# A change to a kernel

A Trainium2 kernel in raw Bass. Each change is traced through the code before it is run; then its result is given, and at the end why.

## The kernel

This version passes the check below. Parts that the changes do not touch are left out, as marked.

~~~python
from contextlib import ExitStack
import concourse.bass as bass
from concourse import mybir
F32 = mybir.dt.float32
I32 = mybir.dt.int32
BF16 = mybir.dt.bfloat16
F16 = mybir.dt.float16
F32R = mybir.dt.float32r
ALU = mybir.AluOpType
ACT = mybir.ActivationFunctionType
AX = mybir.AxisListType
ds = bass.ds
P = 128
N, D = 6250, 256
NT = -(-N // P)
NP = NT * P
# ... lines 17 to 26 left out
GW = GT * P
HW = GW // 2
U = 4
S = 4
SU = S * U
AHEAD = SU - U
V = 8
LAYERS = 5
# ... lines 35 to 40 left out
START = 1
TW = D + 4
AW = HEADS + HX
TRI = 3 * HEADS
GAW = AW + TRI // 2
def chunks_of(edges):
    most = (edges + NT * (P - 1)) // P
    return -(-most // SU) * SU
NC1 = chunks_of(E1)
NC2 = chunks_of(E2)
FIRST_A, CUTS_A, DVE_A, DVE_C = 160, (48, 176), 27, 24
# ... lines 52 to 58 stand in the diff
KEYS = NT + HK
LQ = -(-(-(-(E1 - HW_N * E1 // NT) // P) + 1) // SU) * SU
LIGHT = (LQ - 1) * P
HEAVY = E1 - LIGHT
HQ = -(-(HEAVY // P + 1) // SU) * SU
NQ = LQ + HQ
LP = -(-(LQ + NT - 1) // SU) * SU
HP = -(-(-(-HEAVY // P) + HK - 1) // SU) * SU
NPR = LP + HP
assert NQ % SU == 0 and LP == LQ + NT - 1 and HEAVY <= HW_N * E1 // NT and NPR <= 1024 and HP < 512
PAIR_ROW, PAIR_SLOT, PAIR_LAND, PAIR_FREE = 32, NPR, 2 * NPR, 2 * NPR + NPR // U
PAIR_HEAVY, PAIR_END = PAIR_FREE + NQ // U, PAIR_FREE + NQ // U + HW_N
# ... lines 71 to 82 left out
class Chain:
    def __init__(self, eng, sem, base=0):
        self.eng, self.sem, self.n = eng, sem, base
    def __call__(self, ins, wait=True):
        self.n = self.n + 1
        ins.then_inc(self.sem, 1)
        if wait:
            self.eng.wait_ge(self.sem, START + self.n)
def hold(eng):
    eng.nop(nofuse=True)
# ... lines 93 to 108 left out
class Sort:
    def __init__(self, sp, sh, T, nchunks, key, rec, row, cw, one, cuts=(), keys=NT, win=None,
                 by_dve=None):
# ... lines 112 to 125 left out
        self.after = sp.sb("after", [lanes, nchunks])
# ... lines 127 to 133 left out
        self.link, self.summed, self.turned = sp.sem("link"), sp.sem("summed"), sp.sem("turned")
# ... lines 135 to 143 left out
    def dve_keys(self, nc, dve):
        link = Chain(dve, self.link)
# ... lines 146 to 162 left out
    def act(self, nc, act):
        act.wait_ge(self.keyed, START + 1)
        spare = [r.bitcast(BF16)[:, 0:self.T] for r in self.rank]
        for n in range(self.by_act + 2):
            if n > 1:
                act.wait_ge(self.summing, START + n - 1)
            nc.scalar.activation(spare[n % 2], self.by16, ACT.Relu, bias=self.sh.below_key[:, ds(self.by_dve + n, 1)],
                                 scale=1.0, accum_out=self.above[:, ds(n, 1)]).then_inc(self.summing, 1)
    def dve_places(self, nc, dve):
        sh, parts, before, keys = self.sh, self.parts, self.begun_at, self.by_dve
        found = [m.bitcast(BF16)[:, 0:self.T] for m in self.mask]
        def counted(w, j):
            dve.wait_ge(self.link, START + before + w - 1)
            nc.vector.tensor_scalar(found[j], self.by16, sh.wincol[0:parts, ds(w, 1)], 0.0, ALU.is_equal, ALU.add,
                                    accum_out=self.count[:, ds(w, 1)]).then_inc(self.link, 1)
# ... lines 178 to 180 left out
        link, keys = Chain(dve, self.link, before + keys), self.keys
# ... lines 182 to 194 left out
        for part, (t0, t1) in enumerate(zip(self.cuts, self.cuts[1:])):
# ... lines 196 to 205 left out
    def _tables(self, nc, dve, link):
# ... lines 207 to 211 left out
        for n, b in enumerate(range(0, self.nchunks, 512)):
# ... lines 213 to 216 left out
    def _place(self, nc, dve, link, t0, t1, more):
        sh, parts, n_t, before = self.sh, self.parts, t1 - t0, link.n
        win, pos, keys = self.by16[:, t0:t1], self.pos[:, t0:t1], self.keys
        mask, rank = [m[:, t0:t1] for m in self.mask], [r[:, t0:t1] for r in self.rank]
        per = 4 if more else 3
        def placed(w, n):
            done = before + w * per
            for j in range(n):
                dve.wait_ge(self.link, START + done - n + 1 + j)
                nc.vector.tensor_scalar(mask[j], win, sh.wincol[0:parts, ds(w + j, 1)], None,
                                        ALU.is_equal).then_inc(self.link, 1)
            for j in range(n):
                dve.wait_ge(self.link, START + done + 1 + j)
                hold(dve)
                nc.vector.tensor_tensor_scan(rank[j], self.one.to_broadcast([parts, n_t]),
                                             mask[j], self.start[0:parts, ds(w + j, 1)], ALU.mult,
# ... lines 233 to 237 left out
            for j in range(n if more else 0):
                dve.wait_ge(self.link, START + done + n + j + 1)
                hold(dve)
                nc.vector.tensor_copy(self.start[0:parts, ds(w + j, 1)],
# ... lines 242 to 244 left out
        dve.wait_ge(self.link, START + before + keys * per)
        link = Chain(dve, self.link, before + keys * per)
# ... lines 247 to 273 left out
class PackedSort(Sort):
    def __init__(self, sp, sh, T, key, rec, row, one, rows, srcs, win):
# ... lines 276 to 281 left out
        self.heavy_at, self.heavy_end = tables[:, PAIR_HEAVY:PAIR_HEAVY + HW_N], tables[:, PAIR_END:PAIR_END + HK]
# ... lines 283 to 285 left out
        self.marks, self.cum, self.low = sp.sb("marks", [P, 3, keys]), sp.sb("cum", [P, keys]), sp.sb("low", [P, keys])
        self.cols, self.split = sp.sb("cols", [HK, 6]), [sp.sb(f"split{n}", [k, P]) for n, k in enumerate((NT, HK))]
# ... lines 288 to 294 left out
        self.total, self.before = sp.sb("total", [P, 1]), self.sums[:, self.spare + 8:self.spare + 9]
        self.at, self.over = sp.sb("at", [P, HW_N]), sp.sb("over", [P, HW_N])
        self.totalled, self.ranked = sp.sem("totalled"), sp.sem("ranked")
    PARTS = ((0, NT, 0, LP, 0, LQ), (NT, KEYS, LP, NPR, LQ, NQ))
# ... lines 299 to 301 left out
    def _mark(self, nc, dve, link):
# ... lines 303 to 310 left out
        link(nc.vector.tensor_tensor(self.within, self.upto[:, HW_N:HW_N + NT], self.upto[:, 0:NT], ALU.subtract))
# ... lines 312 to 316 left out
        link(nc.vector.tensor_scalar(self.at, sh.wincol[:, 0:HW_N], sh.first[:, 0:1], None, ALU.add))
# ... lines 318 to 324 left out
        link(nc.vector.tensor_scalar(cand, away, float(HW_N), None, ALU.is_lt))
# ... lines 326 to 340 left out
    def _tables(self, nc, dve, link):
        sh, keys, row = self.sh, self.keys, slice(PAIR_ROW, PAIR_ROW + 1)
        ends = self.ends[:, 1:keys + 1]
        last, cut, begin = (self.marks[:, n, :] for n in range(3))
# ... lines 345 to 364 left out
        for n, (k0, k1, p0, p1, c0, c1) in enumerate(self.PARTS):
# ... lines 366 to 407 left out
        nc.tensor.matmul(self.before, self.sh.below, self.total, start=True, stop=True).then_inc(self.ranked, 1)
# ... lines 409 to 426 left out
        for n, (k0, k1, _, _, c0, c1) in enumerate(self.PARTS):
# ... lines 428 to 430 left out
    def __init__(self, sp, T, row, rec, table, last_lanes=P):
        self.T, self.row, self.rec, self.table, self.last_lanes = T, row, rec, table, last_lanes
# ... lines 433 to 454 left out
def numbers_of(nc, engine, table, at, n, high):
    return nc.values_load_multi_w_load_instructions(
        table[0:1, ds(at, n)], engines=[engine], min_val=0, max_val=high,
        skip_runtime_bounds_check_because="PackedSort makes it from counts of windows and chunks")[1]
class Gather:
    def __init__(self, sp, nchunks, nodes, table, width, place=True):
        self.table, self.width = table, width
# ... lines 462 to 470 left out
    def _fetch(self, nc, i, s):
        for u in range(U):
            c = i * SU + s * U + u
            nc.gpsimd.indirect_dma_start(
                out=self.rows[s][:, u, :], out_offset=None, in_=self.table,
                in_offset=bass.IndirectOffsetOnAxis(ap=self.nodes(c), axis=0)).then_inc(self.here[s], 16)
class Aggregate:
    def __init__(self, sp, sh, g, edges, cw, agg, agge=None, place=True, by=None):
# ... lines 479 to 504 left out
    def _matrices(self, nc, dve, it, i, s, edge_terms):
        dve.wait_ge(self.g.used, START + it * SU + s * U)
        hold(dve)
        for u in range(U):
            c = i * SU + s * U + u
            place, weight = self.edges[:, ds(c, 1), 1], self.edges[:, ds(c, 1), 2]
            ins = nc.vector.tensor_scalar(self.hot[s][:, u, :], self.sh.iota, place, weight, ALU.is_equal, ALU.mult)
        ins.then_inc(self.hot_ready, 1)
    def _sums(self, nc, dve, it, i, s, edge_terms):
        for u, w in enumerate(windows_of(nc, mybir.EngineType.DVE, self.cw, i * SU + s * U, U)):
            dve.wait_ge(self.g.used, START + it * SU + (s * U + u + 1 + AHEAD))
            dve.wait_ge(self.added[(u - 1) % U], START + it * S + s + (u > 0))
            to = self.agg[:, :, ds(w * P, P)]
            prod = self.bank[u][:, 0:D].rearrange("p (f n) -> p f n", f=FB)
            nc.vector.tensor_tensor(to, to, prod, ALU.add).then_inc(self.added[u], 1)
            if edge_terms:
                dve.wait_ge(self.edge_added, START + it * SU + (s * U + u + U))
                te = self.agge[:, ds(w * P, P)]
# ... lines 523 to 532 left out
class FromList(Gather):
    def pool_layer(self, nc, pool, l, a, edge_terms):
        for i in range(chunks_in(l) // SU):
            if i:
                free = numbers_of(nc, mybir.EngineType.Pool, a.free, i * S - (S - 1), S, NPR)
# ... lines 538 to 544 left out
class PairAggregate(Aggregate):
# ... lines 546 to 572 left out
    def _matrices(self, nc, dve, l, i, s, edge_terms):
        dve.wait_ge(self.g.used, START + pairs_before(l) + i * SU + s * U)
        hold(dve)
        if edge_terms:
            windows = windows_of(nc, mybir.EngineType.DVE, self.cw, i * SU + s * U, U)
        for u in range(U):
            c = i * SU + s * U + u
            place, weight = self.place[:, ds(c, 1)], self.weight[:, ds(c, 1)]
            if edge_terms:
                ins = nc.vector.scalar_tensor_tensor(self.hot[s][:, u, :], self.sh.iota, place,
                                                     self.by[:, ds(windows[u] * P, P)], ALU.is_equal, ALU.mult,
# ... lines 584 to 605 left out
    def act(self, nc, act, l, edge_terms, zero, before_set, after_set):
        for i in range(0, self.turns_in(l)):
            it = pairs_before(l) // SU + i
            land = numbers_of(nc, mybir.EngineType.Activation, self.land, i * S, S, NQ // U)
            for s in range(S):
                before_set(i, s)
                near, attr = self.near[s % self.HALVES], self.attr[s % self.HALVES]
                slots = numbers_of(nc, mybir.EngineType.Activation, self.slots, i * SU + s * U, U, SU - 1)
                act.wait_ge(self.g.used, START + it * SU + (s * U + AHEAD - (self.HALVES - 1) * U))
                act.wait_ge(self.landed, (land[s] & 255) + (START + chunks_before(l) // U))
                for u, slot in enumerate(slots):
                    nc.scalar.copy(near[:, u, :], self.flat[:, ds(slot * TW, TW)]).then_inc(self.copied, 1)
                if edge_terms:
                    act.wait_ge(self.copied, START + it * SU + (s * U + U))
                    hold(act)
                    for u, slot in enumerate(slots):
                        nc.scalar.activation(attr[:, u, :], self.raw.rearrange("p t w -> p (t w)")[
                            :, ds(slot * RC + 2, 4)], ACT.Identity, bias=zero[:, 0:1],
                                             scale=near[:, u, D:D + 1]).then_inc(self.attr_made, 1)
                after_set(i, s)
    def sp(self, nc, sp, l, edge_terms):
# ... lines 627 to 634 left out
        def give(i, s, done):
            sp.wait_ge(self.attr_made, done + START)
            hold(sp)
            sp.dma_start(self.raw[:, s * U:(s + 1) * U, :],
                         self.listed[:, ds(i * SU + s * U, U), :]).then_inc(self.raw_here[s], 16)
# ... lines 640 to 648 left out
        for i in range(1, turns):
            free = numbers_of(nc, mybir.EngineType.SP, self.free, i * S - (S - 1), S, NPR)
# ... lines 651 to 655 left out
class Blocks:
    RING, LEAD = 3, 32
    APART = -(-GCODES // 512) * 512
    def __init__(self, sp, sh, rows, take, table):
        tables = rows[PAIR_ROW:PAIR_ROW + 1, :].bitcast(I32)
        self.sh, self.table = sh, table
        self.windows, self.end = tables[:, PAIR_KEY:PAIR_KEY + HP], tables[:, PAIR_END:PAIR_END + HK]
        self.source, self.cell = take(P, HP), take(P, HP)
        self.codes = take(P, GCODES // 2).bitcast(F16)
        self.src_hot = [take(P, P // 2).bitcast(BF16) for _ in range(self.RING)]
        self.cell_hot = [take(P, GCODES // 2).bitcast(BF16) for _ in range(self.RING)]
# ... lines 667 to 671 left out
        self.stored = [sp.sem(f"stored{j}", dma=True) for j in range(2)]
# ... lines 673 to 676 left out
    def half(self, j):
        return self.bank[:, j * self.APART:j * self.APART + GCODES]
    def dve(self, nc, dve):
        nc.vector.memset(self.zero, 0.0).then_inc(self.zeroed, 1)
        for j in range(2):
            nc.vector.memset(self.half(j), 0.0).then_inc(self.clear, 1)
        for n in range(HW_N // HG):
# ... lines 684 to 686 left out
        for n in range(HP):
            j = n % self.RING
            if n >= self.RING:
                dve.wait_ge(self.paired, START + n - self.RING + 1)
# ... lines 691 to 694 left out
    def pe(self, nc, pe):
        for n in range(0, HP, 4):
            for k, w in enumerate(numbers_of(nc, mybir.EngineType.PE, self.windows, n, 4, HK - 1)):
                j = (n + k) % self.RING
# ... lines 699 to 701 left out
                for b in range(0, GCODES, 512):
                    m = min(512, GCODES - b)
                    ins = nc.tensor.matmul(self.bank[:, ds((w & 1) * self.APART + b, m)], self.src_hot[j],
# ... lines 705 to 707 left out
    def act(self, nc, act):
        act.wait_ge(self.zeroed, START + 1)
        act.wait_ge(self.ready, START + 1)
        for w in range(HK):
            if w % 4 == 0 and w + 1 < HK:
                ends = numbers_of(nc, mybir.EngineType.Activation, self.end, w, min(4, HK - w), HP)
            if w > 1:
                act.wait_ge(self.stored[w % 2], w // 2 * 16)
# ... lines 716 to 720 left out
            nc.scalar.copy(self.kept[w % 2], self.half(w % 2)).then_inc(self.taken, 1)
            act.wait_ge(self.taken, START + w + 1)
            nc.scalar.activation(self.half(w % 2), self.zero.to_broadcast([P, GCODES]),
                                 ACT.Identity).then_inc(self.clear, 1)
    def sp(self, nc, sp):
        for w in range(HK):
            at = w // NT * GCODES
            sp.wait_ge(self.taken, START + w + 1)
            hold(sp)
            sp.dma_start(self.table[w % NT, :, at:at + GCODES], self.kept[w % 2]).then_inc(self.stored[w % 2], 16)
        for j in range(2):
            sp.wait_ge(self.stored[j], len(range(j, HK, 2)) * 16)
class Dense:
# ... lines 734 to 744 stand in the diff
    def __init__(self, sp, sh, rows, table, blocks, banks, at_of):
        tables = rows[PAIR_ROW:PAIR_ROW + 1, :].bitcast(I32)
        self.sh, self.table, self.blocks, self.bank = sh, table, blocks, banks
        self.at = tables[:, PAIR_HEAVY:PAIR_HEAVY + HW_N]
        flat = sh.h.rearrange("p f n -> p (f n)")
        self.halves = at_of("dense_halves", 0, self.TABLE).rearrange("p (k q d) -> p k q d", k=HW_N, q=2)
        slots = self.TABLE + self.SLOTS * self.SLOT
        assert slots <= FB * NP
        self.slot = [flat[:, self.TABLE + j * self.SLOT:self.TABLE + (j + 1) * self.SLOT].bitcast(F16).rearrange(
            "p (w c) -> p w c", w=self.SPAN) for j in range(self.SLOTS)]
        inside = (FB * NP - slots) // self.CHUNK
        self.chunk = [at_of(f"dense_chunk{j}", slots + j * self.CHUNK, self.CHUNK) for j in range(min(inside, self.RING))]
        self.chunk += [sp.sb(f"dense_chunk{j}", [P, self.CHUNK], F32R) for j in range(len(self.chunk), self.RING)]
        self.fresh_here = sp.sem("dense_fresh_here", dma=True)
        self.here = [sp.sem(f"dense_here{j}", dma=True) for j in range(self.SLOTS)]
        self.cut, self.split = sp.sem("dense_cut"), sp.sem("dense_split")
        self.widened, self.spent = sp.sem("dense_widened"), sp.sem("dense_spent")
        self.scaled, self.joined = sp.sem("dense_scaled"), sp.sem("dense_joined")
    def of_set(self, k):
        return range(k * self.CHUNKS // self.SETS, (k + 1) * self.CHUNKS // self.SETS)
    def ended(self, g):
        return ((g + 1) * HW_N * self.SETS - 1) // self.CHUNKS
    def width(self, g):
        return min(self.SPAN, NT - g * self.SPAN)
    def load_table(self, nc, act, l, k0, n):
        windows = numbers_of(nc, mybir.EngineType.Activation, self.at, k0, n, NT - 1)
        for k, w in enumerate(windows):
            act.dma_start(self.halves[:, k0 + k, 1, :].bitcast(F32),
                          self.table[ds(w * P, P), 0:D]).then_inc(self.fresh_here, 16)
    def load_blocks(self, nc, act, d, unit):
        g, q = divmod(unit, self.QUARTERS)
        n, j = self.width(g), (d * self.LOADS + unit) % self.SLOTS
        act.dma_start(self.slot[j][:, 0:n, :],
# ... lines 778 to 792 stand in the diff
        d, k = l - 1, i * S + s - self.FIRST
        if k < 0:
            return
        for c in self.of_set(k):
            (g, w), at = divmod(c, HW_N), d * self.CHUNKS + c
            (unit, m), n = divmod(c, self.PER), self.width(g)
            load = d * self.LOADS + unit
            if m == 0:
                act.wait_ge(self.here[load % self.SLOTS], (load // self.SLOTS + 1) * 16)
            if m == 1 and unit and unit - 1 + self.SLOTS < self.LOADS:
                act.wait_ge(self.widened, START + at - 1)
                hold(act)
                self.load_blocks(nc, act, d, unit - 1 + self.SLOTS)
            if at >= self.RING:
                act.wait_ge(self.spent, START + at - self.RING + 1)
            nc.scalar.copy(self.chunk[at % self.RING][:, 0:n * P].rearrange("p (w c) -> p w c", w=n),
                           self.slot[load % self.SLOTS][:, 0:n, m * P:(m + 1) * P]).then_inc(self.widened, 1)
    def pe(self, nc, pe, l, i, s):
        d, k = l - 1, i * S + s - self.FIRST
        if k < 0:
            return
        for c in self.of_set(k):
# ... lines 815 to 821 stand in the diff
                bank = self.bank[(g * FB + f) % len(self.bank)]
                for half in range(2):
                    ins = nc.tensor.matmul(bank[:, 0:n * P], self.halves[:, w, half, f * P:(f + 1) * P],
                                           self.chunk[at % self.RING][:, 0:n * P], start=(w == 0 and half == 0),
                                           stop=(w == HW_N - 1 and half == 1))
            ins.then_inc(self.spent, 1)
# ... lines 828 to 840 stand in the diff
        if groups:
            settled()
        for g in groups:
            n, at = self.width(g) * P, g * self.SPAN * P
            dve.wait_ge(self.spent, START + d * self.CHUNKS + (g + 1) * HW_N)
            for f in range(FB):
                u = d * self.UNITS + g * FB + f
                bank = self.bank[(g * FB + f) % len(self.bank)][:, 0:n]
                nc.vector.tensor_tensor(bank, bank, self.sh.dinv_row[:, at:at + n], ALU.mult).then_inc(self.scaled, 1)
                dve.wait_ge(self.scaled, START + u + 1)
# ... lines 851 to 853 left out
def group_rows(table, g):
    return table[ds(g * GW, GW), :].rearrange("(t p) d -> p t d", p=P)
class Grow:
    HB1, HB2, PRES, SLOTS1, SLOTS2, HIDS = 4, 2, 3, 3, 4, 4
    LEAD, COST1, COST2 = 64, 5.0, 1.76
    def __init__(self, sp, sh, spare, room, x0, both, x2, first, router, mixture):
# ... lines 860 to 877 left out
        self.pre = [sp.ps(f"pre{j}", [P, 512])[:, 0:HW] for j in range(self.PRES)]
# ... lines 879 to 896 left out
        self.link = sp.sem("link")
# ... lines 898 to 943 left out
    def pe(self, nc, pe):
        sh = self.sh
        def up1(g, b):
            for m in range(2):
                k, at = (g * self.HB1 + b) * 2 + m, g * GW + m * HW
                if k >= self.PRES:
                    pe.wait_ge(self.act1, START + k - self.PRES + 1)
                for f in range(FB):
                    ins = nc.tensor.matmul(self.pre[k % self.PRES], self.v1[:, f, b * P:(b + 1) * P],
                                           self.tok[:, f, at:at + HW], start=(f == 0), stop=(f == FB - 1))
# ... lines 954 to 1011 left out
        def up2(n):
# ... lines 1013 to 1015 left out
            for b in range(self.HB2):
                for m in range(2):
                    k, at = (n * self.HB2 + b) * 2 + m, g * GW + m * HW
                    if k >= self.PRES:
                        pe.wait_ge(self.act2, START + k - self.PRES + 1)
                    for f in range(FB):
                        ins = nc.tensor.matmul(self.pre[k % self.PRES], self.w1[:, e, f, b * P:(b + 1) * P],
                                               self.tok[:, f, at:at + HW], start=(f == 0), stop=(f == FB - 1))
# ... lines 1024 to 1053 left out
    def act(self, nc, act):
        def relu(g, b):
            if g > 1 and b == 0:
                act.wait_ge(self.y1, START + (g - 1) * GT)
            for m in range(2):
                k = (g * self.HB1 + b) * 2 + m
                act.wait_ge(self.pre1, START + k + 1)
                nc.scalar.activation(self.hid1[g % 2][:, b, m * HW:(m + 1) * HW], self.pre[k % self.PRES], ACT.Relu,
# ... lines 1062 to 1074 left out
        def gelu(n):
# ... lines 1076 to 1078 left out
            for b in range(self.HB2):
                for m in range(2):
                    k = (n * self.HB2 + b) * 2 + m
                    act.wait_ge(self.pre2, START + k + 1)
                    nc.scalar.activation(self.hid2[n % self.HIDS][:, b, m * HW:(m + 1) * HW], self.pre[k % self.PRES],
# ... lines 1084 to 1207 left out
class Norm:
    def __init__(self, sp, sh, src, normed=None, both=None, tok=None, head=None, head_out=None, add=None,
# ... lines 1210 to 1219 left out
        self.link, self.stored = sp.sem("link"), sp.sem("stored")
# ... lines 1221 to 1241 left out
    def sp(self, nc, sp):
        def load(g, j):
            sp.dma_start(self.x[j % self.depth], group_rows(self.src, g)).then_inc(self.here[j % self.depth], 16)
        def load_next(g, j):
            done = g + (2 - self.depth)
            sp.wait_ge(self.stored, START + done * (16 * self.stores))
# ... lines 1248 to 1251 left out
        def store(g, j):
            if self.summed is not None:
# ... lines 1254 to 1257 left out
                sp.dma_start(group_rows(self.summed, g), self.x[j % self.depth]).then_inc(self.stored, 16)
            sp.wait_ge(self.out_done, START + g + 1)
            hold(sp)
            if self.normed is not None:
                sp.dma_start(group_rows(self.normed, g), self.xn).then_inc(self.stored, 16)
            if self.both is not None:
                sp.dma_start(group_rows(self.both, g), self.sum).then_inc(self.stored, 16)
# ... lines 1265 to 1272 left out
        sp.wait_ge(self.stored, START + NG * 16 * self.stores)
    PER = 3
    def dve(self, nc, dve):
        def group(g, j, i, last):
# ... lines 1277 to 1296 left out
            if self.normed is not None or self.both is not None:
                dve.wait_ge(self.stored, START + g * (16 * self.stores))
# ... lines 1299 to 1366 left out
class LastNorm:
    BUFS = 3
    def __init__(self, sp, sh, src, head, h16, known, summed, table, take):
        self.sh, self.src, self.head, self.h16, self.summed, self.table = sh, src, head, h16, summed, table
        self.att, self.row, self.prod, self.node, self.low = known
# ... lines 1372 to 1380 left out
        self.stored = [sp.sem(f"stored{j}", dma=True) for j in range(self.BUFS)]
        self.head_here, self.att_here = sp.sem("head_here", dma=True), sp.sem("att_here", dma=True)
        self.applied, self.add_turned, self.added = sp.sem("applied"), sp.sem("add_turned"), sp.sem("added")
        self.var_done, self.root_done, self.link = sp.sem("var_done"), sp.sem("root_done"), sp.sem("link")
        self.xn_done, self.turned, self.copied = sp.sem("xn_done"), sp.sem("turned"), sp.sem("copied")
        self.head_done, self.head_used, self.row_ready = sp.sem("head_done"), sp.sem("head_used"), sp.sem("row_ready")
    def sp(self, nc, sp, head, att, weights):
        def load(g):
            j = g % self.BUFS
            if g >= self.BUFS:
                sp.wait_ge(self.stored[j], g // self.BUFS * 16)
# ... lines 1392 to 1394 left out
        def store_rows(g):
            sp.wait_ge(self.row_ready, START + g + 1)
            hold(sp)
            sp.dma_start(group_rows(self.table, g), self.row[:, g * GT:(g + 1) * GT, :]).then_inc(self.rows_stored, 16)
# ... lines 1399 to 1401 left out
        for n, of in enumerate(att):
            sp.dma_start(self.att[:, n, :], of.partition_broadcast(P)).then_inc(self.att_here, 16)
        load(2)
        for g in range(NG):
            sp.wait_ge(self.added, START + (g + 1) * GT)
            hold(sp)
            sp.dma_start(group_rows(self.summed, g), self.x[g % self.BUFS]).then_inc(self.stored[g % self.BUFS], 16)
# ... lines 1409 to 1415 left out
        for j in range(self.BUFS):
            sp.wait_ge(self.stored[j], len(range(j, NG, self.BUFS)) * 16)
# ... lines 1418 to 1479 left out
    def dve(self, nc, dve):
        link = Chain(dve, self.link)
# ... lines 1482 to 1512 left out
        def rows(g):
            here = slice(g * GT, (g + 1) * GT)
            h16, row, prod, rest = self.h16[:, here], self.row[:, here], self.prod[:, here], self.low[:, here]
# ... lines 1516 to 1542 left out
class Degree:
    COLS = 16
    STEPS = -(-E1T // COLS)
    def __init__(self, sp, sh, win, rec, out):
# ... lines 1547 to 1551 left out
        self.low, self.dinv = sp.sb("low", [NT, P]), sp.sb("dinv", [NT, P])
# ... lines 1553 to 1558 left out
        self.stored = sp.sem("stored", dma=True)
    def columns(self, i):
        return min(self.COLS, E1T - i * self.COLS)
    def dve_end(self, nc, dve):
# ... lines 1563 to 1565 left out
        nc.vector.tensor_scalar(self.low, self.deg, 1.0, None, ALU.min).then_inc(self.floored, 1)
# ... lines 1567 to 1571 left out
        nc.vector.tensor_tensor(self.dinv, self.dinv, self.low, ALU.mult).then_inc(self.dinv_done, 1)
# ... lines 1573 to 1602 left out
    def sp(self, nc, sp):
        sp.wait_ge(self.dinv_done, START + 1)
        sp.dma_start(self.out, self.dinv).then_inc(self.stored, 16)
        sp.wait_ge(self.stored, 16)
class LayerWeights:
    def __init__(self, sp, mlp_w, mlp_b, ew1, ew2, bn_g, bn_b):
        self.d = mlp_w, mlp_b, ew1, ew2, bn_g, bn_b
        self.w = sp.sb("w", [P, 2 * FB, D])
        self.ewt, self.b = sp.sb("ewt", [P, LAYERS, FB, 4]), sp.sb("b", [P, LAYERS * FB])
        self.bn_g, self.bn_b = (sp.sb(n, [P, LAYERS * FB]) for n in ("bn_g", "bn_b"))
        self.loaded, self.ew_clear = sp.sem("loaded", dma=True), sp.sem("ew_clear")
        self.w_here = sp.sem("w_here", dma=True)
    LOADED = (3 + 1 + LAYERS) * 16
# ... lines 1616 to 1619 left out
    def sp(self, nc, sp):
# ... lines 1621 to 1629 left out
        for l in range(LAYERS):
            sp.dma_start(self.ewt[:, l, 1, 0:3], ew2[l].rearrange("k p -> p k"),
                         allow_slow_non_contiguous=True).then_inc(self.loaded, 16)
class Layers:
    TILES = NP // HW
    LAST = N - (NP // HW - 1) * HW
    RING = 2 * GT
    STORES = [(g * GT, g * GT + GT, g % 2) for g in range(NG - 1)] + [(NT - GT, NT - 3, 0), (NT - 3, NT, 2)]
    STORED = (4, 3, 1)
    def __init__(self, sp, sh, scat, edges, pairs, table, blocks, given):
        self.sh, self.scat, self.given, self.table = sh, scat, given, table
        self.w, self.ewt, self.b, self.bn_g, self.bn_b = given.w, given.ewt, given.b, given.bn_g, given.bn_b
        self.loaded, self.w_here = given.loaded, given.w_here
        self.g = FromList(sp, NQ, lambda c: edges[:, c:c + 1], table, TW, place=False)
# ... lines 1644 to 1647 left out
        self.rows = place[:, 0:self.RING * TW].rearrange("p (t w) -> p t w", t=self.RING)
# ... lines 1649 to 1651 left out
        self.stats, self.mv = sp.sb("stats", [P, FB, self.TILES, 6]), sp.sb("mv", [P, FB, 2])
# ... lines 1653 to 1656 left out
        self.edge_banks = [self.own[:, o, 0:HW] for o in range(FB)] + [bank[:, 0:HW] for bank in self.a.bank]
        self.edge_made, self.edge_joined = sp.sem("edge_made"), sp.sem("edge_joined")
        self.ewp = tabled[0:4, 0, 0:D]
        self.link, self.var_done, self.root_done = sp.sem("link"), sp.sem("var_done"), sp.sem("root_done")
        self.zeroed, self.begun = sp.sem("zeroed"), sp.sem("begun", dma=True)
        self.normed, self.cleared, self.edge_clear = sp.sem("normed"), sp.sem("cleared"), sp.sem("edge_clear")
        self.tab_done, self.row_done = sp.sem("tab_done"), sp.sem("row_done")
        self.stored = [sp.sem(f"stored{n}") for n in range(3)]
        self.ew_made, self.ew_kept = sp.sem("ew_made"), sp.sem("ew_kept")
        self.own_done, self.own_added = sp.sem("own_done"), sp.sem("own_added")
        self.dense = Dense(sp, sh, rows, table, blocks, [self.own[:, o, :] for o in range(FB)] +
                           [tabled[:, k, :] for k in range(2)], sh.inside_h)
        self.relu_done, self.bn_ready = sp.sem("relu_done"), sp.sem("bn_ready")
    def own_base(self, l):
        return l * self.TILES
# ... lines 1672 to 1679 stand in the diff
            words = D if l else TW
            for t0, t1, n in self.STORES:
                sp.wait_ge(self.row_done, START + l * NT + t1)
                hold(sp)
                at = t0 % self.RING
                sp.dma_start(self.table[t0 * P:t1 * P, 0:words].rearrange("(t p) d -> p t d", p=P),
                             self.rows[:, at:at + t1 - t0, 0:words]).then_inc(self.stored[n], 16)
            self.a.sp(nc, sp, l, l == 0)
            if l + 1 < LAYERS:
                sp.wait_ge(self.own_done, START + self.own_base(l) + self.TILES)
                hold(sp)
                self.given.mix(sp, l + 1)
    def act(self, nc, act):
        sh = self.sh
        act.wait_ge(self.begun, 1)
        act.wait_ge(self.loaded, LayerWeights.LOADED)
        act.wait_ge(self.zeroed, START + 1)
        def clear(l):
            for m in range(self.TILES):
                for f in range(FB):
                    ins = nc.scalar.activation(sh.agg[:, f, m * HW:(m + 1) * HW], self.zero.to_broadcast([P, HW]),
                                               ACT.Identity, bias=self.b[:, l * FB + f:l * FB + f + 1])
                ins.then_inc(self.cleared, 1)
        def normalise(l):
            act.wait_ge(self.bn_ready, START + l)
            for m in range(self.TILES):
                for f in range(FB):
                    here = sh.h[:, f, m * HW:(m + 1) * HW]
                    ins = nc.scalar.activation(here, here, ACT.Relu, bias=sh.shift[:, f:f + 1],
                                               scale=sh.scale[:, f:f + 1])
                ins.then_inc(self.normed, 1)
        for l in range(LAYERS):
            if l:
                normalise(l)
            clear(l)
            def h_free(l=l):
                act.wait_ge(self.own_done, START + self.own_base(l + 1))
                for n in range(3):
                    act.wait_ge(self.stored[n], START + (l + 1) * (self.STORED[n] * 16))
                hold(act)
            def before_set(i, s, l=l):
                if l:
                    self.dense.act(nc, act, l, i, s, h_free)
            def after_set(i, s, l=l):
                if l:
                    self.dense.widen(nc, act, l, i, s)
            self.a.act(nc, act, l, l == 0, self.zero, before_set, after_set)
            for b in range(U):
                act.wait_ge(self.a.added[b], START + pairs_before(l + 1) // U)
            if l:
                act.wait_ge(self.dense.joined, START + l * Dense.UNITS)
            for m in range(self.TILES):
                act.wait_ge(self.own_added, START + self.own_base(l + 1))
                if l == 0:
                    act.wait_ge(self.edge_joined, START + (m + 1) * FB)
                here = slice(m * HW, (m + 1) * HW)
# ... lines 1736 to 1738 left out
    def pool(self, nc, pool):
        nc.gpsimd.memset(self.agge, 0.0).then_inc(self.edge_clear, 1)
        at = GROW_D + SPREAD_D + BUILD_D
        self.scat.pool(nc, pool, at, at + FIRST_D)
        at = at + FIRST_D
        for l in range(LAYERS):
            for n in range(3):
                pool.wait_ge(self.stored[n], START + (l + 1) * (self.STORED[n] * 16))
            hold(pool)
            self.g.pool_layer(nc, pool, l, self.a, l == 0)
            if l + 1 < LAYERS:
                self.scat.pool(nc, pool, at, at + PER_D[l])
                at = at + PER_D[l]
    def pe(self, nc, pe):
# ... lines 1753 to 1755 left out
        def nodes(l):
            w = self.w
            pe.wait_ge(self.w_here, (l + 1) * 16)
            for t in range(NT):
                if l:
                    pe.wait_ge(self.normed, START + (l - 1) * self.TILES + ((t + 1) * P - 1) // HW + 1)
# ... lines 1762 to 1772 left out
        def own(l, m):
            pe.wait_ge(self.own_added, START + self.own_base(l) + m)
            hold(pe)
            for o in range(FB):
                for kk in range(FB):
                    ins = nc.tensor.matmul(self.own[:, o, 0:HW], self.w[:, kk, o * P:(o + 1) * P],
                                           sh.h[:, kk, ds(m * HW, HW)], start=(kk == 0),
                                           stop=(l == 0 and kk == FB - 1))
                if l:
                    ins = nc.tensor.matmul(self.own[:, o, 0:HW], self.ewm[:, o * P:(o + 1) * P],
                                           self.agge[:, ds(m * HW, HW)], start=False, stop=True)
            ins.then_inc(self.own_done, 1)
        def edge(m):
            for o in range(FB):
# ... lines 1787 to 1789 left out
                nc.tensor.matmul(self.edge_banks[n % len(self.edge_banks)], self.ewm[:, o * P:(o + 1) * P],
                                 self.agge[:, m * HW:(m + 1) * HW], start=True, stop=True).then_inc(self.edge_made, 1)
        pe.wait_ge(self.begun, 1)
        pe.wait_ge(self.loaded, LayerWeights.LOADED)
        for l in range(LAYERS):
# ... lines 1795 to 1797 left out
            for i in range(self.a.turns_in(l)):
                for s in range(S):
# ... lines 1800 to 1803 left out
                    if l:
                        self.dense.pe(nc, pe, l, i, s)
            if l == 0:
                pe.wait_ge(self.ew_kept, START + 1)
                pe.wait_ge(self.a.edge_added, START + NPR + U)
                pe.wait_ge(self.own_added, START + self.TILES)
                for b in range(U):
                    pe.wait_ge(self.a.added[b], START + NPR // U)
                for m in range(self.TILES):
                    edge(m)
    def dve(self, nc, dve):
        sh = self.sh
        link = Chain(dve, self.link)
# ... lines 1817 to 1820 left out
        def node_rows(l):
            per = [0, 0, 0]
            for t0, t1, n in self.STORES:
                if l or t0 >= self.RING:
                    dve.wait_ge(self.stored[t0 // GT % 2], START + (l * self.STORED[t0 // GT % 2] +
                                                                   max(0, t0 // GT // 2)) * 16)
                if l and t0 // GT == 0:
                    dve.wait_ge(self.stored[2], START + l * 16)
                at = t0 % self.RING
# ... lines 1830 to 1832 left out
                for t in range(t0, t1):
                    dve.wait_ge(self.tab_done, START + l * NT + t + 1)
                    nc.vector.tensor_scalar(self.rows[:, t % self.RING, 0:D], self.tab[t % self.ntab],
# ... lines 1836 to 1838 left out
        def add_own(at, m):
            dve.wait_ge(self.own_done, START + at + m + 1)
            hold(dve)
            here = sh.agg[:, :, ds(m * HW, HW)]
            nc.vector.tensor_tensor(here, here, self.own[:, :, 0:HW], ALU.add).then_inc(self.own_added, 1)
        def add_edge(m):
            for o in range(FB):
                n = m * FB + o
                here = sh.agg[:, o, m * HW:(m + 1) * HW]
# ... lines 1848 to 1850 left out
        def after_set(l, i, s):
# ... lines 1852 to 1854 left out
            if m is not None:
                settled()
                add_own(self.own_base(l), m)
                dve.wait_ge(self.own_added, START + self.own_base(l) + m + 1)
            if l:
                self.dense.dve(nc, dve, l, i, s, settled)
        def spread(l, m, n):
            dve.wait_ge(self.relu_done, START + l * self.TILES + m + 1)
            for o in range(FB):
                ins = nc.vector.bn_stats(self.stats[:, o, m, :], sh.h[:, o, m * HW:m * HW + n])
            return ins
        for l in range(LAYERS):
            node_rows(l)
            dve.wait_ge(self.cleared, START + (l + 1) * self.TILES)
            for n in range(3):
                dve.wait_ge(self.stored[n], START + (l + 1) * (self.STORED[n] * 16))
# ... lines 1871 to 1875 left out
            for m in range(self.TILES):
                if l == 0:
                    add_edge(m)
                    if m:
                        spread(l, m - 1, HW)
                elif m < self.TILES - 1:
                    spread(l, m, HW)
            link(spread(l, self.TILES - 1, self.LAST))
# ... lines 1884 to 1901 left out
class Shares:
    def __init__(self, sp, v, E, all_first, share, tiles=None):
        self.v, self.E, self.all_first, self.share = v, E, all_first, share
        if tiles is None:
            tiles = [sp.sb(n, [P, NT, E]) for n in ("rank", "cmp", "ex")] + [sp.sb(n, [P, NT]) for n in ("most", "total")]
        self.rank, self.cmp, self.ex, self.most, self.total = tiles
        self.low_done, self.ex_done = sp.sem("gate_low"), sp.sem("gate_ex")
    def dve(self, nc, dve, link):
        E = self.E
# ... lines 1911 to 1927 left out
EARLY, BESIDE = 3, 4
# ... lines 1929 to 1932 left out
class Tail:
    EARLY, ALL = EARLY, XD
    STORED = EARLY * NG
    AT = {unit: n for n, unit in enumerate(ORDER)}
# ... lines 1937 to 1949 left out
    def __init__(self, sp, sh, h16, table, edges, cw, share, known, weights, spent, ys, room, base, out, hots):
        self.base, self.out, self.hots = base, out, hots
        self.sh, self.h16, self.table, self.edges, self.cw = sh, h16, table, edges, cw
# ... lines 1953 to 1968 left out
        self.att, self.row, self.prod, self.node, self.low = known
# ... lines 1970 to 2002 left out
        halves = lambda bank: [bank[:, 0:D], bank[:, D:2 * D]]
# ... lines 2004 to 2024 left out
    def sp(self, nc, sp):
# ... lines 2026 to 2067 left out
        sp.wait_ge(self.y_stored, START + self.STORED * 16)
        self.sp_sum(nc, sp)
    def sp_sum(self, nc, sp):
# ... lines 2071 to 2084 left out
        sp.wait_ge(self.split, START + (self.ALL_STEPS - 1) * 4 + 1)
# ... lines 2086 to 2100 left out
        at, last = (NG - 1) * GW, (NG - 1) % bufs
# ... lines 2102 to 2135 left out
    def act(self, nc, act):
# ... lines 2137 to 2145 left out
        def lift(g, j):
# ... lines 2147 to 2150 left out
            nc.scalar.copy(self.all[:, ds(k * U, U), :], self.rows[s][:, :, 0:AW]).then_inc(self.kept, 1)
# ... lines 2152 to 2195 left out
        nc.scalar.activation(self.low, self.low, ACT.Exp).then_inc(self.self_ex, 1)
# ... lines 2197 to 2228 left out
    def pe(self, nc, pe):
# ... lines 2230 to 2308 left out
        def windows(k):
# ... lines 2310 to 2370 left out
    def dve(self, nc, dve):
        sh = self.sh
        link = Chain(dve, self.link)
# ... lines 2374 to 2408 left out
        def largest(g, j, last):
# ... lines 2410 to 2413 left out
            windows = windows_of(nc, mybir.EngineType.DVE, self.cw, k * U, U)
# ... lines 2415 to 2447 left out
        def cut(k, h, part):
            pay, rest, pay3 = self.pay[h], self.pay_rest, self.pay3[h]
            dve.wait_ge(self.split, START + k * 4 + (part + 1))
            if part == 0:
                nc.vector.tensor_copy(pay3[:, 0], pay).then_inc(self.split, 1)
            elif part == 1:
                nc.vector.tensor_tensor(rest, pay, pay3[:, 0], ALU.subtract).then_inc(self.split, 1)
            elif part == 2:
                nc.vector.tensor_copy(pay3[:, 1], rest).then_inc(self.split, 1)
# ... lines 2457 to 2477 left out
        def pays(k):
# ... lines 2479 to 2486 left out
            nc.vector.tensor_tensor(pay, rows[:, :, HEADS:AW].rearrange("p u (a x) -> p u a x", a=HEADS), ex,
                                    ALU.mult).then_inc(self.split, 1)
# ... lines 2489 to 2539 left out
class AddTurned:
    def __init__(self, sp, sh, table):
        self.sh, self.table = sh, table
# ... lines 2543 to 2546 left out
    def sp(self, nc, sp):
        def load(t, j, n):
            sp.wait_ge(self.turned, START + t - 1) if n is None else sp.wait_ge(self.turned, START)
            hold(sp)
            sp.dma_start(self.x[j], self.table[ds(t * P, P), :]).then_inc(self.here[j], 16)
# ... lines 2552 to 2588 left out
        self.made, self.taken, self.link, self.coded = sp.sem("made"), sp.sem("taken"), sp.sem("link"), sp.sem("coded")
# ... lines 2590 to 2631 left out
        link = Chain(dve, self.link)
# ... lines 2633 to 2660 left out
def program(nc, x, src, dst, edge_attr_4, edge_weight, L0_gnn_W1, L0_gnn_b1, L0_gnn_W2, L0_gnn_b2, L0_ffn_router_w,
# ... lines 2662 to 2664 left out
    table = lambda name, shape: nc.dram_tensor(name, shape, F32, kind="Internal").ap()
# ... lines 2666 to 2674 left out
    with ExitStack() as whole:
# ... lines 2676 to 2689 left out
        def cut(whole_tile, begin=0):
# ... lines 2691 to 2726 left out
        def setup(space):
# ... lines 2728 to 2734 left out
            stored, listA_here = sp_.sem("stored", dma=True), sp_.sem("listA_here", dma=True)
# ... lines 2736 to 2745 left out
            with nc.Block() as block:
                @block.sync
                def _(sp):
# ... lines 2749 to 2760 left out
                    sp.dma_start(x0[0:N, :], x).then_inc(stored, 16)
                    sp.wait_ge(padded, START + 4)
                    hold(sp)
                    sp.dma_start(x0[N:NP, :], zero).then_inc(stored, 16)
                    for pad, lst in zip(pads[1:], (listC, listD)):
                        sp.dma_start(lanes(lst), pad.rearrange("p c w -> p (c w)")).then_inc(stored, 16)
                    sp.wait_ge(stored, 4 * 16)
# ... lines 2768 to 2947 left out
        def messages(space):
# ... lines 2949 to 2988 left out
            with ExitStack() as part:
                build = Blocks(Space(nc, part, sp_.sems, "msg_blocks"), sh, rows, cut(sh.agg, NQ * RC), blocks)
# ... lines 2991 to 3122 left out
~~~

## The check

Each version is built for the chip and then run in the instruction-level simulator with its race detector on. The run must end, and the outputs must be finite and agree with the reference within bounds. A version can fail by a data race, a semaphore race, a deadlock, NaN or inf, wrong values, a read of memory that it has not written, or a refusal by the build. The simulator fills memory that was never written with NaN and refuses most reads of bytes that still belong to an earlier tile.

## Change 1, to the kernel above

~~~diff
--- before.py
+++ after.py
@@ -52,7 +52,7 @@
 GROW_D, SPREAD_D, BUILD_D, FIRST_D, PER_D = 4, 14, 220, 36, (70, 52, 52, 52)
 EVERY, RINGS = 8, 3
 RA, RC, RD = 3, 6, 2
-HW_N, HG = 20, 2
+HW_N, HG = 22, 2
 HCODES = HW_N * P
 GCODES = HCODES // HG
 HK = HG * NT
@@ -734,11 +734,14 @@
     SPAN = 2
     GROUPS = -(-NT // SPAN)
     UNITS = GROUPS * FB
-    QUARTERS, SLOTS, RING = 4, 3, 4
+    QUARTERS, SLOTS, RING = 11, 5, 3
     PER = HW_N // QUARTERS
     LOADS = GROUPS * QUARTERS
-    OWN_LAST = (NP // HW - 1) * 5 // 4
-    LOAD, SPLIT, BLOCKS, FIRST, LAG = OWN_LAST + 3, OWN_LAST + 8, OWN_LAST + 14, OWN_LAST + 16, 2
+    OWN_SETS, OWN_TILES = 7, 5
+    OWN_LAST = (NP // HW - 1) * OWN_SETS // OWN_TILES
+    PARTS = 5
+    CUT = [n * HW_N // 5 for n in range(6)]
+    LOAD, SPLIT, BLOCKS, FIRST, LAG = OWN_LAST + 4, OWN_LAST + 7, OWN_LAST + 8, OWN_LAST + 13, 2
     SETS = LP // U - FIRST
     CHUNKS = GROUPS * HW_N
     TABLE, SLOT, CHUNK = HW_N * 2 * D, SPAN * PER * P // 2, SPAN * P
@@ -778,15 +781,13 @@
                       self.blocks[g * self.SPAN:g * self.SPAN + n, :, q * self.PER * P:(q + 1) * self.PER * P].rearrange(
                           "w p c -> p w c")).then_inc(self.here[j], 16)
     def act(self, nc, act, l, i, s, ready):
-        n, per = i * S + s - self.LOAD, HW_N // S
+        n = i * S + s - self.LOAD
         if n == 0:
             ready()
-        if 0 <= n < S:
-            for k0 in range(n * per, (n + 1) * per, 4):
-                self.load_table(nc, act, l, k0, min(4, (n + 1) * per - k0))
+        if n >= 0:
+            for k0 in range(n * 8, min(HW_N, n * 8 + 8), 4):
+                self.load_table(nc, act, l, k0, min(4, HW_N - k0))
         if i * S + s == self.BLOCKS:
-            act.wait_ge(self.split, START + l * S)
-            hold(act)
             for unit in range(self.SLOTS):
                 self.load_blocks(nc, act, l - 1, unit)
     def widen(self, nc, act, l, i, s):
@@ -815,7 +816,7 @@
             (g, w), at = divmod(c, HW_N), d * self.CHUNKS + c
             n = self.width(g)
             if w == 0:
-                pe.wait_ge(self.split, START + l * S)
+                pe.wait_ge(self.split, START + l * self.PARTS)
                 pe.wait_ge(self.joined, START + d * self.UNITS + max(0, g * FB + FB - len(self.bank)))
             pe.wait_ge(self.widened, START + at + 1)
             for f in range(FB):
@@ -828,13 +829,12 @@
     def dve(self, nc, dve, l, i, s, settled):
         d, k = l - 1, i * S + s - self.FIRST
         n = i * S + s - self.SPLIT
-        if 0 <= n < S:
+        if 0 <= n < self.PARTS:
             if n == 0:
                 dve.wait_ge(self.fresh_here, l * HW_N * 16)
-            per = HW_N // S
-            high, low = (self.halves[:, n * per:(n + 1) * per, half, :] for half in range(2))
+            high, low = (self.halves[:, self.CUT[n]:self.CUT[n + 1], half, :] for half in range(2))
             fresh = low.bitcast(F32)
-            link = Chain(dve, self.cut, d * S + n)
+            link = Chain(dve, self.cut, d * self.PARTS + n)
             link(nc.vector.tensor_copy(high, fresh))
             nc.vector.tensor_tensor(low, fresh, high.bitcast(F32), ALU.subtract).then_inc(self.split, 1)
         groups = [g for g in range(self.GROUPS) if k == min(self.ended(g) + self.LAG, self.SETS - 1)]
@@ -1672,8 +1672,9 @@
     def own_at(self, l, i, s):
         if l == 0:
             return i if s == S - 1 and i < self.TILES else None
-        n = -(-(i * S + s) * 4 // 5)
-        return n if n < self.TILES and n * 5 // 4 == i * S + s else None
+        sets, tiles = Dense.OWN_SETS, Dense.OWN_TILES
+        n = -(-(i * S + s) * tiles // sets)
+        return n if n < self.TILES and n * sets // tiles == i * S + s else None
     def sp(self, nc, sp):
         nc.sync.sem_inc(self.begun, 1)
         for l in range(LAYERS):
~~~

### Trace

1. Hunks in order.
 - Hunk 1: `HW_N` 20 to 22, which moves HCODES, GCODES, LQ, HQ, LP, HP and PAIR_END.
 - Hunk 2: QUARTERS 11, SLOTS 5, RING 3. New OWN_SETS, OWN_TILES, PARTS and CUT. LOAD, SPLIT, BLOCKS and FIRST move. SLOT, TABLE and `here` (3 to 5 semaphores) follow.
 - Hunk 3: `Dense.act` loads the table 8 windows a set; the `split` wait before the block loads goes.
 - Hunk 4: the PE wait on `split` uses PARTS.
 - Hunk 5: `Dense.dve` cuts in five parts by CUT; the base of `cut` changes.
 - Hunk 6: `own_at` spaces the own tiles 7 sets per 5 tiles.

2. Sizes of hunk 1. NT = 49, NP = 6272, HCODES = 2816, GCODES = 1408, HK = 98 as before. APART = 3*512 = 1536, the same as for 1280, so the two halves still take six PSUM banks, with matmul pieces 512, 512, 384. Codes below 1408 are exact in F16. Blocks stores at `w // NT * GCODES`, so the second half begins at 1408 and ends at 2816.

3. Do the asserts still hold? E1 is not printed. LQ is a multiple of 16 and NT-1 = 48 is too, so `LP == LQ + NT - 1` holds always. LIGHT is at least E1 - HW_N*E1//NT, so the HEAVY term holds. For E1 near 100000 (an assumption): LQ = 432, HEAVY = 44832, HQ = 352, LP = 480, HP = 448, NPR = 928, inside 1024 and 512. At 20 windows the same E1 gives NPR 928 and NQ 784 as well, so the pair tables barely move. The row's width and PAIR_KEY are left out.

4. Space in h. TABLE = 22*2*256 = 11264 words, PER = 2, SLOT = 2*2*128//2 = 256, five slots 1280. The sum is 12544, and `FB * NP` = 12544: `assert slots <= FB * NP` holds with equality. `inside` = 0, so three chunks go to `sp.sb`: 3*256*4 = 3072 bytes. Formerly (12544-12160)//256 = 1 chunk lay inside and three outside, the same 3072 bytes. Two more semaphores are taken; their total cannot be formed.
 Blocks within agg: under that E1, 4704 + 896 + 704 + 192 + 2112 is 8608 words; its buffer `kept` would bring about 1408 more, still below 12544.

5. Slot shapes. 256 words as F16 are 512 elements, `w=2`, so c = 256 = PER*P. Block columns run to 11*256 = 2816, the end of HCODES. For g = 24 the width is 1 and `0:n` covers it. Chunk c = 22g+w gives unit 11g + w//2, and `divmod(unit, QUARTERS)` returns that g.

6. Table loads. LOAD = 18+4 = 22. Set 22 loads windows 0-7, set 23 8-15, set 24 starts at 16 and 20 with counts 4 and 2; at n = 3 `range(24, 22)` is empty. That is 22 DMAs, and DVE at SPLIT = 25 waits `l * HW_N * 16` = 352l, the full sum, so no partial DMA count is relied on.

7. Split. CUT = 0, 4, 8, 13, 17, 22; the comprehension names only the global HW_N, so class scope is harmless. Sets 25-29 do n = 0..4. The chain base `d * PARTS + n` follows one `cut` increment per part, so its wait names precisely that copy. `split` reaches 5l after layer l, which is what PE awaits. The five slices cover all 22 windows before the first matmul.

8. The removed `split` wait at BLOCKS = 26. Could the block DMAs overwrite something live while DVE is still splitting? Slots start at word 11264 of h; DVE touches `halves`, words 0 to 11263. The remaining users of the slot words are PE's matmuls on `sh.h`, ACT's `normalise` and the previous layer's accesses. `ready()` at set 22 waits `own_done` for all 14 tiles and holds, earlier on the same ACT stream. The own matmuls came after `normed`, and ACT waited `dense.joined` at the previous layer's end, behind every `widened` copy. Nothing of the slots needed the split.

9. Slot recycling with PER = 2. For unit 1, m = 1, c = 3: ACT waits `START + at - 1`, so the first two copies (chunks 0 and 1) are done, exactly unit 0; then load 5 goes to slot 0. In general chunk at-2 is the last of unit-1. Unit 270 issues load 274, the last of 275. Per slot, load L waits (L//5+1)*16, and L+5 is issued only after L was awaited and read, so two DMAs never share a semaphore in flight; the Trainium skill's DMA page warns of that mixing. 275 % 5 = 0 keeps the next layer's slots aligned.

10. RING 3. The copy of chunk `at` waits spent at-2, that is, chunks through at-3 consumed, the previous user of the buffer. 550 % 3 = 1 does no harm since `at` is global.
 Can it deadlock? Under the same E1, SETS = 120-31 = 89, six or seven chunks a set. ACT in set x then waits for PE's dense chunks of set x. Those follow pair work whose copies ACT issued before `after_set`, so PE can reach them.

11. PE's bank wait. Four banks; group g needs joined 2g-2, groups through g-2. Group g starts in set floor(3.56g+0.16); group g-2 joins two sets after floor(3.56(g-1)-e). The floors differ by at least 3, so DVE joins at least one set earlier. For g = 2: start 7, ended(0) = 3, joined at 5. The last: ended(24) = 88 is capped to 88; ended(23) = 85 joins at 87. All 25 groups are met once.

12. `own_at`: n = 0..13 fall on sets 0, 1, 2, 4, 5, 7, 8, 9, 11, 12, 14, 15, 16, 18. For x = 18, ceil(90/7) = 13 and 13*7//5 = 18. For x = 3, n = 3 but 3*7//5 = 4, so None. Every tile appears once. OWN_LAST = 18 precedes LOAD 22 by four sets, one more than before, so ACT's wait in `ready` names work that needs only copies already issued.
 The own PSUM banks pass to Dense only after DVE's `own_added` wait for tile 13 and then all splits, which PE awaits at `w == 0`.

13. The rest of PackedSort uses HW_N symbolically (`upto[:, HW_N:HW_N + NT]`, `wincol[:, 0:HW_N]`); its left-out lines cannot be followed.

14. Weighing. No fault appears in the printed lines. The riskiest new access is the block load into slots without the split wait; `act.wait_ge(self.own_done, START + self.own_base(l + 1))` in `h_free`, with slots starting at TABLE, closes it. Remaining doubt lies in the hidden table widths and the semaphore total. The forecast is that the version passes.

Verdict before the run: it passes the check (chance of passing: 82 in 100).

### Result

The version passed the check. It also gave the right result on a Trainium2 chip.

## Why change 1 passed

A near version deadlocked:

~~~text
DeadlockException: Deadlock detected!
simulate(): machine quiescent with 7 timeline(s) still parked — deadlock:
  Core 0: DVE waits for SP, SP waits for PL, PL waits for ACT, ACT waits for PE, PE waits for DVE.
  Core 0: DVE is stuck at I-175718 (TensorCopy, kernel.py:834): p5_layers_dense_fresh_here (Sem143) is 0 and must be >= 352. SP I-57662 (DMACopy, kernel.py:776) would add 16, but comes 86 instructions after I-57398, where SP is stuck; 87 more instructions would add to it.
[cut]
~~~

From that version to this one:

~~~diff
--- before.py
+++ after.py
@@ -742,5 +742,5 @@
     PARTS = 5
     CUT = [n * HW_N // 5 for n in range(6)]
-    BLOCKS, SPLIT, FIRST, LAG = OWN_LAST + 4, OWN_LAST + 4, OWN_LAST + 10, 2
+    LOAD, SPLIT, BLOCKS, FIRST, LAG = OWN_LAST + 4, OWN_LAST + 7, OWN_LAST + 8, OWN_LAST + 13, 2
     SETS = LP // U - FIRST
     CHUNKS = GROUPS * HW_N
@@ -770,10 +770,9 @@
     def width(self, g):
         return min(self.SPAN, NT - g * self.SPAN)
-    def load_table(self, nc, sp):
-        for k0 in range(0, HW_N, 4):
-            windows = numbers_of(nc, mybir.EngineType.SP, self.at, k0, min(4, HW_N - k0), NT - 1)
-            for k, w in enumerate(windows):
-                sp.dma_start(self.halves[:, k0 + k, 1, :].bitcast(F32),
-                             self.table[ds(w * P, P), 0:D]).then_inc(self.fresh_here, 16)
+    def load_table(self, nc, act, l, k0, n):
+        windows = numbers_of(nc, mybir.EngineType.Activation, self.at, k0, n, NT - 1)
+        for k, w in enumerate(windows):
+            act.dma_start(self.halves[:, k0 + k, 1, :].bitcast(F32),
+                          self.table[ds(w * P, P), 0:D]).then_inc(self.fresh_here, 16)
     def load_blocks(self, nc, act, d, unit):
         g, q = divmod(unit, self.QUARTERS)
@@ -783,6 +782,11 @@
                           "w p c -> p w c")).then_inc(self.here[j], 16)
     def act(self, nc, act, l, i, s, ready):
+        n = i * S + s - self.LOAD
+        if n == 0:
+            ready()
+        if n >= 0:
+            for k0 in range(n * 8, min(HW_N, n * 8 + 8), 4):
+                self.load_table(nc, act, l, k0, min(4, HW_N - k0))
         if i * S + s == self.BLOCKS:
-            ready()
             for unit in range(self.SLOTS):
                 self.load_blocks(nc, act, l - 1, unit)
@@ -1686,11 +1690,4 @@
                 sp.wait_ge(self.own_done, START + self.own_base(l) + self.TILES)
                 hold(sp)
-            if l:
-                sp.wait_ge(self.own_done, START + self.own_base(l) + self.TILES)
-                for n in range(3):
-                    sp.wait_ge(self.stored[n], START + (l + 1) * (self.STORED[n] * 16))
-                hold(sp)
-                self.dense.load_table(nc, sp)
-            if l + 1 < LAYERS:
                 self.given.mix(sp, l + 1)
     def act(self, nc, act):
@@ -1719,4 +1716,6 @@
             def h_free(l=l):
                 act.wait_ge(self.own_done, START + self.own_base(l + 1))
+                for n in range(3):
+                    act.wait_ge(self.stored[n], START + (l + 1) * (self.STORED[n] * 16))
                 hold(act)
             def before_set(i, s, l=l):
~~~

The place most easily broken is the wait `dve.wait_ge(self.fresh_here, l * HW_N * 16)` at set SPLIT: 22 × 16 = 352 in the first dense layer, the count in the message. Whoever adds it must not itself need DVE past that set.

In the near version SP issued the table loads, after `self.a.sp(nc, sp, l, l == 0)`. The message shows the ring: DVE waits for SP, SP for PL, PL for ACT, ACT for PE, PE for DVE. SP was parked 86 instructions before its first table load, likely within the list work of `a.sp`, whose loops are partly left out. The 1 + 87 instructions that would add are 88, 22 for each of four layers.

In this version ACT issues them at sets 22 to 24 and DVE waits at set 25. ACT's `ready()` needs `own_done` of 14 tiles, the last at set 18, and `stored`, awaited by `h_free` before the table is read. Both come before set 22, so no edge returns to set 25.

The rule comes from the message and code: an engine's queue position decides whether its increment can arrive. Which single line of the near version would have sufficed is not run.

The trace in hindsight. Step 12 decides it: the last own tile is at set 18 and LOAD at 22, so ACT's wait names earlier work; step 6 adds 22 × 16 = 352 with loads at sets 22 to 24 and DVE's wait at 25. The gap: no step asked which queue must issue the loads, the near version's fault, and step 8 cites `own_done` without the `stored` waits that guard the table read. Step 10's deadlock question covers only the chunk ring of ACT and PE. Steps 3, 4, 10 and 11 rest on an assumed E1, and steps 3 and 13 on left-out lines. The pass settles the doubts about table width and semaphore total.

To carry over. When loads that another engine awaits mid-layer change place or queue, list what precedes them on the issuing engine and check that none of it needs the waiting engine beyond its wait.
